# A change to a kernel

A Trainium2 kernel in raw Bass. Each change is traced through the code before it is run; then its result is given, and at the end why.

## The inputs

From the reference program:

~~~python
kernel_name = 'mk_pixart_resid_d1_seqx_r8_e7ac68'
~~~

The reference program's inputs, by name, type and shape:

~~~text
x: float32 [32, 128, 128]
ctx_1024: float32 [32, 128, 128]
condB_pt: float32 [32]
_lenS2: int32 [32]
L0_xcond_W_a: float32 [128, 128]
L0_xcond_W_c: float32 [128, 256]
L0_ffn_W_gate: float32 [128, 8]
L0_ffn_W_in: float32 [8, 128, 512]
L0_ffn_b_in: float32 [8, 512]
L0_ffn_W_out: float32 [8, 512, 128]
L0_ffn_b_out: float32 [8, 128]
~~~

## The kernel

This version passes the check below. Parts that the changes do not touch are left out, as marked.

~~~python
import numpy as np
import concourse.bass as bass
from concourse import mybir
from contextlib import ExitStack
F32 = mybir.dt.float32
F32R = mybir.dt.float32r
# ... lines 7 to 12 stand in the diff
P = 128
NB = 32
GB = 4
NG = NB // GB
NH = 2
HB = NB // NH
HG = NG // NH
E = 8
K = 2
M = 512
MC = M // P
ST = (HB * P * K + E * (P - 1)) // P
T = NH * ST
ROW = 132
# ... lines 27 to 29 left out
UN = 4
WCH = 1024
EPS = 1e-5
WINDOW = 16.0
DEV_POW = 128.0
# ... lines 35 to 41 stand in the diff
        def sem(name):
            return es.enter_context(nc.semaphore(name))
        bank = [es.enter_context(nc.psum_tensor(f"bank{i}", [P, 512], F32)) for i in range(8)]
# ... lines 45 to 56 stand in the diff
        tilei = sb("tilei", [P, ST])
        filler = sb("filler", [P, ROW])
        wa, wc = sb("wa", [P, P]), sb("wc", [P, 2 * P])
        waT, wcT = sb("waT", [P, P]), sb("wcT", [P, 2, P])
# ... lines 61 to 79 stand in the diff
        encT, Gs, Vs = sb("encT", [P, GB, P]), sb("Gs", [P, GB, P]), sb("Vs", [P, 2, GB, P])
        nmax, ssum, rinv = sb("nmax", [P, 2, GB]), sb("ssum", [P, 2, GB]), sb("rinv", [P, 2, GB])
        ex, al, alT = sb("ex", [P, GB, P]), sb("al", [P, GB, P]), sb("alT", [P, GB, P])
# ... lines 83 to 89 stand in the diff
        m1, m2, k1, k2 = (sb(n, [P, HB]) for n in ("m1", "m2", "k1", "k2"))
        md, me, mw = (sb(n, [P, HB]) for n in ("md", "me", "mw"))
        wt = sb("wt", [P, K, NB])
# ... lines 93 to 96 left out
        ecmp, eraw = sb("ecmp", [P, ST, E]), sb("eraw", [P, ST])
        eidf, eidi = sb("eidf", [P, T]), sb("eidi", [P, T], I32)
        xin = [sb(f"xin{i}", [P, ROW]) for i in range(UN)]
        xhi = [sb(f"xhi{i}", [P, P], F32R) for i in range(2)]
# ... lines 101 to 117 stand in the diff
        s_yb = [sem(f"s_yb{a}") for a in range(2)]
        s_out = sem("s_out")
        s_cst, s_id, s_fil2 = sem("s_cst"), sem("s_id"), sem("s_fil2")
# ... lines 121 to 142 stand in the diff
            v = r + d
# ... lines 144 to 164 stand in the diff
                sp.dma_start(xs[:, bass.ds(GB * g, GB), :],
                             x[bass.ds(GB * g, GB)].rearrange("b q h -> q b h")).then_inc(s_x[a], 16)
            def load_ctx(k, a):
# ... lines 168 to 192 stand in the diff
                wait(sp, t_dst, t - UN + 1)
                sp.dma_start(xin[a][:, :], slots[bass.ds(t * P, P), :]).then_inc(s_xin[a], 16)
            sp.wait_ge(s_scat[0], 16 * K * HB)
# ... lines 196 to 212 left out
            ev = eout.rearrange("(p n) d -> p n d", p=P)
# ... lines 214 to 222 left out
        @block.gpsimd
        def _(pool):
            g = nc.gpsimd
# ... lines 226 to 231 stand in the diff
            g.affine_select(out=ident[:, :], in_=ident[:, :], compare_op=ALU.not_equal, fill=1.0,
                            base=0, pattern=[[-1, P]], channel_multiplier=1).then_inc(s_id, 1)
            g.affine_select(out=tri[:, :], in_=tri[:, :], compare_op=ALU.is_gt, fill=0.0,
                            base=0, pattern=[[1, P]], channel_multiplier=-1).then_inc(s_id, 1)
            g.memset(neg[:, :], -1e9).then_inc(s_cst, 1)
            g.memset(ones_b[:, :], 1.0).then_inc(s_cst, 1)
            g.memset(ones8[:, :], 1.0).then_inc(s_cst, 1)
# ... lines 239 to 241 left out
            g.memset(filler[:, 0:P], 0.0).then_inc(s_fil2, 1)
            g.memset(filler[:, P:ROW], SKIP).then_inc(s_fil2, 1)
            g.iota(rows[:, :, TOKEN], [[K, NB]], base=0, channel_multiplier=K * NB,
                   allow_small_or_imprecise_dtypes=True).then_inc(s_cst, 1)
            g.memset(rows[:, :, SECOND + 1:ROW], 0.0).then_inc(s_cst, 1)
            def rstd(mv, ve, rs, a, s_mv, s_ve, s_rs, n):
                pool.wait_ge(s_mv, n)
# ... lines 249 to 303 stand in the diff
                    return
                t = UN * kk + a
                pool.wait_ge(t_y, t + 1)
                pool.wait_ge(t_dst, t + 1)
                wait(pool, s_idle, t)
# ... lines 309 to 417 stand in the diff
                    act.wait_ge(t_xT, t + 1)
                    wait(act, t_up, t - 1)
                    sc.activation(xhi[a % 2][:, :], p_xT[:, 0:P], ACT.Copy).then_inc(t_xhi, 1)
            act.wait_ge(t_xT, 1)
            sc.activation(xhi[0][:, :], p_xT[:, 0:P], ACT.Copy).then_inc(t_xhi, 1)
# ... lines 423 to 431 left out
        def _(dve):
# ... lines 433 to 436 left out
            v.tensor_scalar(w_lo[:, :], ptc[:, :], -WINDOW, 0.0, ALU.add, ALU.max).then_inc(s_w1, 1)
            v.tensor_scalar(dist[:, :], idx[:, :], ptc[:, :], None, ALU.subtract).then_inc(s_w1, 1)
            dve.wait_ge(s_w1, 3)
            v.tensor_scalar(w_hi[:, :], ptc[:, :], WINDOW, lenf[:, :], ALU.add, ALU.min).then_inc(s_w2, 1)
            v.tensor_tensor(dist2[:, :], dist[:, :], dist[:, :], ALU.mult).then_inc(s_w3, 1)
            v.tensor_scalar(below[:, :], idx[:, :], w_lo[:, :], None, ALU.is_lt).then_inc(s_w2, 1)
# ... lines 443 to 455 stand in the diff
            def normalise(dstf, src, mv, rs, a, s_rs, s_done, n):
                dve.wait_ge(s_rs, n)
                for b in range(GB):
                    ins = v.tensor_scalar(dstf(b), src(b), mv[:, a, b, 0:1], rs[:, a, b:b + 1], ALU.subtract, ALU.mult)
                ins.then_inc(s_done, 1)
            def xsrc(g):
                return lambda b: xs[:, bass.ds(GB * g + b, 1), :].squeeze(1) if not isinstance(g, int) else xs[:, GB * g + b, :]
            def stats1(kk, a):
# ... lines 464 to 519 stand in the diff
                step(k, 0)
                step(k, 1)
            links = [0]
            def link(ins):
                links[0] += 1
                ins.then_inc(s_r, 1)
                dve.wait_ge(s_r, links[0])
            def wide(ap):
# ... lines 528 to 534 stand in the diff
                def first_of(src, m, k, oh):
                    link(v.tensor_reduce(m[:, :], src, AX, ALU.max))
                    link(v.tensor_tensor(r1[:, :, :], src, wide(m[:, :]), ALU.is_equal))
                    link(v.tensor_tensor(r2[:, :, :], r1[:, :, :], rev, ALU.mult))
# ... lines 539 to 546 left out
            def place(h):
# ... lines 548 to 572 left out
                v.tensor_tensor(wt[:, 1, n], me[:, :], wt[:, 0, n], ALU.mult).then_inc(s_route, 1)
# ... lines 574 to 576 left out
            step(3, 1)
            step(4, 0)
            step(4, 1)
# ... lines 580 to 608 stand in the diff
            def lo_x(t, a):
# ... lines 610 to 615 stand in the diff
                g = 2 * k + a
                dve.wait_ge(s_yb[a], 16 * (k + 1))
                for j in range(K):
                    if j:
                        dve.wait_ge(s_f1, g + 1)
                    for b in range(GB):
                        xa = xs[:, bass.ds(GB * g + b, 1), :].squeeze(1)
                        ins = v.scalar_tensor_tensor(xa, yb[:, a, K * b + j, :], wt[:, j, bass.ds(GB * g + b, 1)], xa,
# ... lines 624 to 629 left out
        def _(pe):
            mm, tr = nc.tensor.matmul, nc.tensor.transpose
# ... lines 632 to 637 left out
            def transpose4(dst_p, src, s):
                for b in range(GB):
# ... lines 640 to 698 stand in the diff
                    ins.then_inc(q["gate"], 1)
            def rank(h):
                pe.wait_ge(s_cnt, h + 1)
                pe.wait_ge(q["logc"], (HG + 1, NG)[h])
# ... lines 703 to 706 left out
                for n in range(HB):
                    ins = mm(p_cnt, ones_b[:, :], cnt[:, n, :], start=n == 0, stop=n == HB - 1)
# ... lines 709 to 716 left out
            step(3, 1)
            step(4, 0)
            step(4, 1)
# ... lines 720 to 743 stand in the diff
                kk, a, ok = live(k, r, 1, T, UN)
                if ok:
                    x_transpose(UN * kk + a, kk, a)
# ... lines 747 to 767 stand in the diff
    import numpy as _np
    import concourse.bacc as _bacc
    from concourse import mybir as _mybir
    from concourse.bass_utils import run_bass_kernel_spmd as _run
    ins = dict(x=x, ctx=ctx_1024, pt=condB_pt, lens=_lenS2, w_a=L0_xcond_W_a, w_c=L0_xcond_W_c, w_gate=L0_ffn_W_gate,
               w_in=L0_ffn_W_in, b_in=L0_ffn_b_in, w_out=L0_ffn_W_out, b_out=L0_ffn_b_out)
# ... lines 774 to 783 left out
~~~

## The check

Each version is built for the chip and then run in the instruction-level simulator with its race detector on. The run must end, and the outputs must be finite and agree with the reference within bounds. A version can fail by a data race, a semaphore race, a deadlock, NaN or inf, wrong values, a read of memory that it has not written, or a refusal by the build. The simulator fills memory that was never written with NaN and refuses most reads of bytes that still belong to an earlier tile.

## Change 1, to the kernel above

~~~diff
--- before.py
+++ after.py
@@ -7,6 +7,7 @@
 BF16 = mybir.dt.bfloat16
 I32 = mybir.dt.int32
 U32 = mybir.dt.uint32
+U8 = mybir.dt.uint8
 ALU = mybir.AluOpType
 ACT = mybir.ActivationFunctionType
 AX = mybir.AxisListType.X
@@ -35,7 +36,8 @@
 def build(nc, x, ctx_in, pt, lens, w_a, w_c, w_gate, w_in, b_in, w_out, b_out, out):
     slots = nc.dram_tensor("slots", [T * P, ROW], F32, kind="Internal").ap()
     eout = nc.dram_tensor("eout", [NROWS, P], F32, kind="Internal").ap()
-    win_d = nc.dram_tensor("win_d", [NB, 2 * P], F32, kind="Internal").ap()
+    mask_d = nc.dram_tensor("mask_d", [NB, P], U8, kind="Internal").ap()
+    gauss_d = nc.dram_tensor("gauss_d", [NB, P], F32, kind="Internal").ap()
     with ExitStack() as es:
         def sb(name, shape, dt=F32):
             return es.enter_context(nc.sbuf_tensor(name, shape, dt))
@@ -45,12 +47,12 @@
         p_encT = p_G = bank[0]
         p_xnT, p_V, p_log, p_S, p_alT, p_O, p_xmT = bank[1], bank[2], bank[3], bank[4], bank[5], bank[6], bank[7]
         p_rank, p_cnt = bank[3][:, 128:256], bank[3][:, 256:256 + E]
-        p_H, p_hT, p_xT, p_Y = [bank[0], bank[1]], [bank[4], bank[5]], bank[7], bank[6]
+        p_H, p_hT, p_xT, p_Y = [bank[0], bank[1]], [bank[4], bank[5]], bank[7], [bank[6], bank[2]]
         ident = sb("ident", [P, P])
         tri = sb("tri", [P, P], BF16)
         ones_b = sb("ones_b", [P, P], BF16)
         neg = sb("neg", [P, 512])
-        mhalf, epsc = sb("mhalf", [P, GB]), sb("epsc", [P, GB])
+        mhalf, epsc, mone = sb("mhalf", [P, GB]), sb("epsc", [P, GB]), sb("mone", [P, GB])
         revidx = sb("revidx", [P, E])
         caps = sb("caps", [P, 16])
         ones8 = sb("ones8", [P, E])
@@ -61,19 +63,20 @@
         wg = sb("wg", [P, E])
         wraw = sb("wraw", [P, 2, WCH])
         wi_hi, wi_lo = sb("wi_hi", [P, E * M], F32R), sb("wi_lo", [P, E * M], F32R)
-        wo_hi, wo_lo = sb("wo_hi", [P, E * M], F32R), sb("wo_lo", [P, E * M], F32R)
+        wo = sb("wo", [P, E * M])
         binb, boutb = sb("binb", [P, E * M]), sb("boutb", [P, E * P])
         ptc, lenc, lenf = sb("ptc", [NB, 1]), sb("lenc", [NB, 1], I32), sb("lenf", [NB, 1])
         idx = sb("idx", [NB, P])
         w_lo, w_hi = sb("w_lo", [NB, 1]), sb("w_hi", [NB, 1])
         below, dist, dist2 = sb("below", [NB, P]), sb("dist", [NB, P]), sb("dist2", [NB, P])
         above = sb("above", [NB, P])
-        winall = sb("winall", [NB, 2 * P])
+        mask, gauss = sb("mask", [NB, P], U8), sb("gauss", [NB, P])
         xs = sb("xs", [P, NB, P])
         enc = sb("enc", [P, 2, GB, P])
-        win = sb("win", [P, 2, GB, 2, P])
+        mk, gs = sb("mk", [P, 2, GB, P], U8), sb("gs", [P, 2, GB, P])
         st1, mv1 = sb("st1", [P, 2, GB, 6]), sb("mv1", [P, 2, GB, 2])
         ve1, rs1 = sb("ve1", [P, 2, GB]), sb("rs1", [P, 2, GB])
+        mr1, nb1 = sb("mr1", [P, 2, GB]), sb("nb1", [P, 2, GB])
         st2, mv2 = sb("st2", [P, 2, GB, 6]), sb("mv2", [P, 2, GB, 2])
         ve2, rs2 = sb("ve2", [P, 2, GB]), sb("rs2", [P, 2, GB])
         xn, xnT = sb("xn", [P, 2, GB, P]), sb("xnT", [P, 2, GB, P])
@@ -83,7 +86,7 @@
         xm, xmT = sb("xm", [P, 2, GB, P]), sb("xmT", [P, GB, P])
         rows = sb("rows", [P, NB, ROW])
         logits = sb("logits", [P, NB, E])
-        idle_v, idle_p = sb("idle_v", [1, 1]), sb("idle_p", [1, 1])
+        idle_v, idle_p = sb("idle_v", [1, 4]), sb("idle_p", [1, 1])
         r1, r2, r3 = (sb(n, [P, HB, E]) for n in ("r1", "r2", "r3"))
         oh1, oh2 = sb("oh1", [P, HB, E]), sb("oh2", [P, HB, E])
         cnt = sb("cnt", [P, HB, E], BF16)
@@ -101,17 +104,17 @@
         xlo = [sb(f"xlo{i}", [P, P], F32R) for i in range(2)]
         pre = [sb(f"pre{i}", [P, M]) for i in range(2)]
         hid = [sb(f"hid{i}", [P, M]) for i in range(2)]
-        hhi = [sb(f"hhi{i}", [P, M], F32R) for i in range(2)]
-        hlo = [sb(f"hlo{i}", [P, M], F32R) for i in range(2)]
+        hT = [sb(f"hT{i}", [P, M]) for i in range(2)]
         ys = [sb(f"ys{i}", [P, P]) for i in range(UN)]
         dst = [sb(f"dst{i}", [P, 1], U32) for i in range(UN)]
         yb = wraw[:, :, :].rearrange("p a (n d) -> p a n d", d=P)
-        s_par, s_wt, s_win, s_wst = sem("s_par"), sem("s_wt"), sem("s_win"), sem("s_wst")
+        s_par, s_win, s_wst, s_wo = sem("s_par"), sem("s_win"), sem("s_wst"), sem("s_wo")
         s_x = [sem(f"s_x{a}") for a in range(2)]
         s_enc = [sem(f"s_enc{a}") for a in range(2)]
         s_winb = [sem(f"s_winb{a}") for a in range(2)]
         s_wraw = [sem(f"s_wraw{a}") for a in range(2)]
-        s_bias, s_fill = sem("s_bias"), sem("s_fill")
+        s_bias = sem("s_bias")
+        s_fill = [sem(f"s_fill{h}") for h in range(NH)]
         s_scat = [sem(f"s_scat{h}") for h in range(NH)]
         s_xin = [sem(f"s_xin{a}") for a in range(UN)]
         s_yst = [sem(f"s_yst{a}") for a in range(UN)]
@@ -121,22 +124,22 @@
         s_w1, s_w2, s_w3, s_g = sem("s_w1"), sem("s_w2"), sem("s_w3"), sem("s_g")
         s_wT, s_wTc = sem("s_wT"), sem("s_wTc")
         s_whi, s_wlo = sem("s_whi"), sem("s_wlo")
-        names = ("st1 mv1 ve1 rs1 xn st2 mv2 ve2 rs2 xm row Tenc encc Txn xnc G Gc V Vc S msk nmx exp rinv al "
+        names = ("st1 mv1 ve1 rs1 mr1 nb1 xn st2 mv2 ve2 rs2 xm row Tenc encc Txn xnc G Gc V Vc S msk nmx exp rinv al "
                  "Tal alc O tanh x1 Txm xmc gate logc").split()
         q = {n: sem("q_" + n) for n in names}
         s_sec, s_cnt, s_rank = sem("s_sec"), sem("s_cnt"), sem("s_rank")
         s_r, s_ra, s_rp, s_route = sem("s_r"), sem("s_ra"), sem("s_rp"), sem("s_route")
         t_xT, t_xhi, t_xlo, t_up, t_pre, t_gelu = (sem("t_" + n) for n in "xT xhi xlo up pre gelu".split())
-        t_hT, t_hhi, t_hlo, t_down, t_y, t_dst = (sem("t_" + n) for n in "hT hhi hlo down y dst".split())
-        s_idle = sem("s_idle")
+        t_hT, t_hc, t_down, t_y, t_dst = (sem("t_" + n) for n in "hT hc down y dst".split())
+        s_idle, s_rows = sem("s_idle"), sem("s_rows")
         s_f1, s_f2 = sem("s_f1"), sem("s_f2")
         block = es.enter_context(nc.Block())
         def wait(eng, s, value):
             if not (isinstance(value, int) and value <= 0):
                 eng.wait_ge(s, value)
-        def apart(eng):
+        def apart(eng, cell=0):
             if eng is nc.vector:
-                nc.vector.memset(idle_v[:, :], 0.0)
+                nc.vector.memset(idle_v[:, cell:cell + 1], 0.0)
             else:
                 nc.gpsimd.tensor_tensor(idle_p[:, :], mhalf[0:1, 0:1], mhalf[0:1, 0:1], ALU.add).then_inc(s_idle, 1)
         def live(k, r, d, n, u):
@@ -144,21 +147,18 @@
             kk, rr = k + v // u, v % u
             return kk, rr, (not isinstance(kk, int)) or 0 <= kk * u + rr < n
         def tile_loop(eng, step):
-            for r in range(UN):
-                step(0, r)
-            with eng.Fori(1, (T - 2) // UN) as k:
-                for r in range(UN):
-                    step(k, r)
-            for u in range((T - 2) // UN * UN, T + 3):
+            turns = (T - 2 * UN) // UN
+            for u in range(2 * UN - 1):
+                step(u // UN, u % UN)
+            with eng.Fori(1, 1 + turns) as k:
+                for r in range(UN - 1, 2 * UN - 1):
+                    step(k + r // UN, r % UN)
+            for u in range(2 * UN - 1 + turns * UN, T + 3):
                 step(u // UN, u % UN)
         @block.sync
         def _(sp):
             sp.dma_start(ptc[:, :], pt.rearrange("(b o) -> b o", o=1)).then_inc(s_win, 16)
             sp.dma_start(lenc[:, :], lens.rearrange("(b o) -> b o", o=1)).then_inc(s_win, 16)
-            sp.dma_start(xs[:, 0:GB, :], x[0:GB].rearrange("b q h -> q b h")).then_inc(s_x[0], 16)
-            sp.dma_start(wa[:, :], w_a).then_inc(s_par, 16)
-            sp.dma_start(wc[:, :], w_c).then_inc(s_par, 16)
-            sp.dma_start(wg[:, :], w_gate).then_inc(s_par, 16)
             def load_x(k, a):
                 g = 2 * k + a
                 wait(sp, s_x[a], 16 * k)
@@ -168,25 +168,57 @@
                 g = 2 * k + a
                 wait(sp, q["Tenc"], g - 1)
                 sp.dma_start(enc[:, a], ctx_in[bass.ds(GB * g, GB)].rearrange("b l h -> l b h")).then_inc(s_enc[a], 16)
+            def load_window(k, a):
+                g = 2 * k + a
                 wait(sp, q["al"], g - 1)
-                sp.dma_start(win[:, a].rearrange("p b t l -> p (b t l)"),
-                             win_d[bass.ds(GB * g, GB), :].rearrange("b l -> (b l)").partition_broadcast(P)
+                sp.dma_start(mk[:, a].rearrange("p b l -> p (b l)"),
+                             mask_d[bass.ds(GB * g, GB), :].rearrange("b l -> (b l)").partition_broadcast(P)
                              ).then_inc(s_winb[a], 16)
+                sp.dma_start(gs[:, a].rearrange("p b l -> p (b l)"),
+                             gauss_d[bass.ds(GB * g, GB), :].rearrange("b l -> (b l)").partition_broadcast(P)
+                             ).then_inc(s_winb[a], 16)
+            def copy_rows(k, a):
+                g = 2 * k + a
+                sp.wait_ge(q["xm"], g + 1)
+                sp.dma_start(rows[:, bass.ds(GB * g, GB), 0:P], xm[:, a]).then_inc(s_rows, 16)
+                sp.wait_ge(s_rows, 16 * (g + 1))
+            load_x(0, 0)
+            load_ctx(0, 0)
+            sp.dma_start(wa[:, :], w_a).then_inc(s_par, 16)
+            sp.dma_start(wc[:, :], w_c).then_inc(s_par, 16)
+            sp.dma_start(wg[:, :], w_gate).then_inc(s_par, 16)
             load_x(0, 1)
             sp.wait_ge(s_g, 2)
-            sp.dma_start(win_d, winall[:, :]).then_inc(s_wst, 16)
-            sp.wait_ge(s_wst, 16)
-            load_ctx(0, 0)
+            sp.dma_start(mask_d, mask[:, :]).then_inc(s_wst, 16)
+            sp.dma_start(gauss_d, gauss[:, :]).then_inc(s_wst, 16)
+            sp.wait_ge(s_wst, 32)
+            load_window(0, 0)
+            load_ctx(0, 1)
             load_x(1, 0)
-            load_ctx(0, 1)
-            with sp.Fori(1, NG // 2 - 1) as k:
-                load_x(k, 1)
-                load_ctx(k, 0)
-                load_x(k + 1, 0)
-                load_ctx(k, 1)
-            load_x(NG // 2 - 1, 1)
-            load_ctx(NG // 2 - 1, 0)
-            load_ctx(NG // 2 - 1, 1)
+            load_window(0, 1)
+            load_x(1, 1)
+            load_ctx(1, 0)
+            load_x(2, 0)
+            load_window(1, 0)
+            def step(k, r):
+                kk, a, ok = live(k, r, 1, NG, 2)
+                if ok:
+                    load_ctx(kk, a)
+                kk, a, ok = live(k, r, 1, NG, 2)
+                if ok:
+                    load_window(kk, a)
+                kk, a, ok = live(k, r, -2, NG, 2)
+                if ok:
+                    copy_rows(kk, a)
+                kk, a, ok = live(k, r, 3, NG, 2)
+                if ok:
+                    load_x(kk, a)
+            step(1, 0)
+            with sp.Fori(1, 2) as k:
+                step(k, 1)
+                step(k + 1, 0)
+            for st in range(5, NG + 2):
+                step(st // 2, st % 2)
             def load_tile(k, a):
                 t = UN * k + a
                 wait(sp, t_xT, t - UN + 1)
@@ -226,6 +258,7 @@
             g.iota(idx[:, :], [[1, P]], base=0, channel_multiplier=0, allow_small_or_imprecise_dtypes=True).then_inc(s_cst, 1)
             g.memset(mhalf[:, :], -0.5).then_inc(s_cst, 1)
             g.memset(epsc[:, :], EPS).then_inc(s_cst, 1)
+            g.memset(mone[:, :], -1.0).then_inc(s_cst, 1)
             g.memset(ident[:, :], 0.0).then_inc(s_id, 1)
             g.memset(tri[:, :], 1.0).then_inc(s_id, 1)
             pool.wait_ge(s_id, 2)
@@ -249,55 +282,52 @@
                 g.tensor_tensor(ve[:, a], mv[:, a, :, 1], epsc[:, :], ALU.add).then_inc(s_ve, 1)
                 pool.wait_ge(s_ve, n)
                 g.tensor_tensor(rs[:, a], ve[:, a], mhalf[:, :], ALU.pow).then_inc(s_rs, 1)
+            def rstd1(kk, a):
+                n = 2 * kk + a + 1
+                rstd(mv1, ve1, rs1, a, q["mv1"], q["ve1"], q["rs1"], n)
+                pool.wait_ge(q["rs1"], n)
+                g.tensor_tensor(mr1[:, a], mv1[:, a, :, 0], rs1[:, a], ALU.mult).then_inc(q["mr1"], 1)
+                pool.wait_ge(q["mr1"], n)
+                g.tensor_tensor(nb1[:, a], mr1[:, a], mone[:, :], ALU.mult).then_inc(q["nb1"], 1)
             def step(k, r):
-                s = 2 * k + r
                 kk, a, ok = live(k, r, -2, NG, 2)
                 if ok:
-                    gg = 2 * kk + a
-                    rstd(mv2, ve2, rs2, a, q["mv2"], q["ve2"], q["rs2"], gg + 1)
-                kk, a, ok = live(k, r, 1, NG, 2)
-                if ok:
-                    rstd(mv1, ve1, rs1, a, q["mv1"], q["ve1"], q["rs1"], 2 * kk + a + 1)
-                kk, a, ok = live(k, r, -2, NG, 2)
-                if ok:
-                    gg = 2 * kk + a
-                    pool.wait_ge(q["xm"], gg + 1)
-                    g.tensor_copy(rows[:, bass.ds(GB * gg, GB), 0:P], xm[:, a]).then_inc(q["row"], 1)
-            def split(i):
-                a, hi, lo = i % 2, wi_hi, wi_lo
-                if i >= E * M // WCH:
-                    hi, lo = wo_hi, wo_lo
-                c = i % (E * M // WCH) * WCH
-                pool.wait_ge(s_wraw[a], 16 * (i // 2 + 1))
-                g.tensor_copy(hi[:, c:c + WCH], wraw[:, a, :]).then_inc(s_whi, 1)
+                    rstd(mv2, ve2, rs2, a, q["mv2"], q["ve2"], q["rs2"], 2 * kk + a + 1)
+                kk, a, ok = live(k, r, 2, NG, 2)
+                if ok:
+                    rstd1(kk, a)
+            def split(k, a):
+                i = 2 * k + a
+                pool.wait_ge(s_wraw[a], 16 * (k + 1))
+                hi = wi_hi[:, bass.ds(i * WCH, WCH)]
+                g.tensor_copy(hi, wraw[:, a, :]).then_inc(s_whi, 1)
                 pool.wait_ge(s_whi, i + 1)
-                g.tensor_tensor(lo[:, c:c + WCH], wraw[:, a, :], hi[:, c:c + WCH].bitcast(F32), ALU.subtract).then_inc(s_wlo, 1)
+                g.tensor_tensor(wi_lo[:, bass.ds(i * WCH, WCH)], wraw[:, a, :], hi.bitcast(F32), ALU.subtract).then_inc(s_wlo, 1)
             def scatter(h, n0, n1):
                 for n in range(n0, n1):
                     for j in range(K):
                         g.indirect_dma_start(slots, bass.IndirectOffsetOnAxis(ap=slot[:, j, n:n + 1], axis=0),
                                              rows[:, n, :], None).then_inc(s_scat[h], 16)
-            rstd(mv1, ve1, rs1, 0, q["mv1"], q["ve1"], q["rs1"], 1)
+            rstd1(0, 0)
+            rstd1(0, 1)
             step(0, 0)
             step(0, 1)
-            for i in range(2 * E * M // WCH // 2):
-                split(i)
             with pool.Fori(1, 3) as k:
                 step(k, 0)
+                split(k - 1, 0)
                 step(k, 1)
+                split(k - 1, 1)
             step(3, 0)
-            pool.wait_ge(s_fill, 32)
+            pool.wait_ge(s_fill[0], 16)
             pool.wait_ge(s_route, 1)
-            pool.wait_ge(q["row"], HG)
+            pool.wait_ge(s_rows, 16 * HG)
             for i, (k, r) in enumerate(((3, 1), (4, 0), (4, 1))):
-                scatter(0, 3 * i, 3 * i + 3)
+                scatter(0, 2 * i, 2 * i + 2)
                 step(k, r)
-            scatter(0, 9, HB)
-            for i in range(2 * E * M // WCH // 2, 2 * E * M // WCH):
-                split(i)
+            scatter(0, 6, HB)
+            pool.wait_ge(s_fill[1], 16)
             pool.wait_ge(s_route, 2)
-            pool.wait_ge(q["row"], NG)
-            scatter(1, HB, NB)
+            pool.wait_ge(s_rows, 16 * NG)
             def store_y(k, r):
                 kk, a, ok = live(k, r, -3, T, UN)
                 if not ok:
@@ -309,109 +339,110 @@
                 apart(nc.gpsimd)
                 g.indirect_dma_start(eout, bass.IndirectOffsetOnAxis(ap=dst[a][:, :], axis=0), ys[a][:, :], None,
                                      bounds_check=NROWS - 1, oob_is_err=False).then_inc(s_yst[a], 16)
-            tile_loop(pool, store_y)
+            for i in range(HB):
+                scatter(1, HB + i, HB + i + 1)
+                for t in (2 * i, 2 * i + 1):
+                    store_y((t + 3) // UN, (t + 3) % UN)
+            t0 = 2 * HB
+            turns = (T - t0) // UN
+            with pool.Fori(t0 // UN, t0 // UN + turns) as k:
+                for r in range(UN):
+                    store_y(k + (r + 3) // UN, (r + 3) % UN)
+            for t in range(t0 + turns * UN, T):
+                store_y((t + 3) // UN, (t + 3) % UN)
         @block.scalar
         def _(act):
             sc = nc.scalar
             def load_w(i):
-                a = i % 2
+                a, n = i % 2, WCH // M
                 if i >= 2:
                     act.wait_ge(s_wlo, i - 1)
-                    act.wait_ge(s_wraw[a], 16 * (i // 2))
-                dst_w = wraw[:, a, :]
-                n = WCH // M
-                e0 = i % (E // n) * n
-                if i < E // n:
-                    act.dma_start(dst_w.rearrange("p (e m) -> p e m", e=n),
-                                  w_in[e0:e0 + n].rearrange("e d m -> d e m")).then_inc(s_wraw[a], 16)
-                else:
-                    act.dma_start(dst_w.rearrange("p (ec d) -> p ec d", d=P),
-                                  w_out[e0:e0 + n].rearrange("e (c m) d -> m (e c) d", m=P)).then_inc(s_wraw[a], 16)
-            load_w(0)
-            load_w(1)
+                act.dma_start(wraw[:, a, :].rearrange("p (e m) -> p e m", e=n),
+                              w_in[i * n:(i + 1) * n].rearrange("e d m -> d e m")).then_inc(s_wraw[a], 16)
+            def fill(h):
+                act.dma_start(slots.rearrange("(h p j) d -> h p j d", h=NH, p=P)[h],
+                              filler[:, :].unsqueeze(1).to_broadcast([P, ST, ROW])).then_inc(s_fill[h], 16)
             act.wait_ge(s_w3, 1)
-            sc.activation(winall[:, P:2 * P], dist2[:, :], ACT.Exp, scale=-1.0 / DEV_POW).then_inc(s_g, 1)
-            act.wait_ge(s_fil2, 2)
-            sl = slots.rearrange("(p j) d -> p j d", p=P)
-            for h in range(2):
-                act.dma_start(sl[:, ST * h:ST * (h + 1), :],
-                              filler[:, :].unsqueeze(1).to_broadcast([P, ST, ROW])).then_inc(s_fill, 16)
-            act.dma_start(binb[:, :], b_in.rearrange("e m -> (e m)").partition_broadcast(P)).then_inc(s_bias, 16)
-            act.dma_start(boutb[:, :], b_out.rearrange("e m -> (e m)").partition_broadcast(P)).then_inc(s_bias, 16)
+            sc.activation(gauss[:, :], dist2[:, :], ACT.Exp, scale=-1.0 / DEV_POW).then_inc(s_g, 1)
             act.wait_ge(s_wT, 3)
             for c in range(3):
                 sc.activation(waT[:, :] if c == 0 else wcT[:, c - 1, :], bank[1][:, c * P:(c + 1) * P],
                               ACT.Copy).then_inc(s_wTc, 1)
-            def evac(dst_ap, src, s_in, s_done, n, s_free=None, v=0):
+            def evac(dst_ap, src, s_in, s_done, n):
                 act.wait_ge(s_in, n)
-                if s_free is not None:
-                    wait(act, s_free, v)
                 sc.activation(dst_ap, src.rearrange("p (b c) -> p b c", b=GB), ACT.Copy).then_inc(s_done, 1)
+            def norm1(kk, a):
+                g = 2 * kk + a
+                act.wait_ge(q["nb1"], g + 1)
+                for b in range(GB):
+                    ins = sc.activation(xn[:, a, b, :], xs[:, bass.ds(GB * g + b, 1), :].squeeze(1), ACT.Identity,
+                                        scale=rs1[:, a, b:b + 1], bias=nb1[:, a, b:b + 1])
+                ins.then_inc(q["xn"], 1)
             def step(k, r):
-                kk, a, ok = live(k, r, -2, NG, 2)
-                if ok:
-                    gg = 2 * kk + a
-                    act.wait_ge(q["O"], gg + 1)
+                k0, a0, ok0 = live(k, r, 0, NG, 2)
+                k1, a1, ok1 = live(k, r, -1, NG, 2)
+                k2, a2, ok2 = live(k, r, -2, NG, 2)
+                kn, an, okn = live(k, r, 1, NG, 2)
+                g0, g1, g2 = 2 * k0 + a0, 2 * k1 + a1, 2 * k2 + a2
+                if ok0:
+                    evac(encT[:, :, :], p_encT[:, :], q["Tenc"], q["encc"], g0 + 1)
+                    evac(xnT[:, a0], p_xnT[:, :], q["Txn"], q["xnc"], g0 + 1)
+                    evac(Gs[:, :, :], p_G[:, :], q["G"], q["Gc"], g0 + 1)
+                    evac(Vs[:, a0], p_V[:, :], q["V"], q["Vc"], g0 + 1)
+                if ok1:
+                    evac(alT[:, :, :], p_alT[:, :], q["Tal"], q["alc"], g1 + 1)
+                if okn:
+                    norm1(kn, an)
+                if ok1:
+                    act.wait_ge(q["O"], g1 + 1)
                     sc.activation(p_O[:, :], p_O[:, :], ACT.Tanh).then_inc(q["tanh"], 1)
-                kk, a, ok = live(k, r, 0, NG, 2)
-                if ok:
-                    gg = 2 * kk + a
-                    evac(encT[:, :, :], p_encT[:, :], q["Tenc"], q["encc"], gg + 1, q["V"], gg)
-                kk, a, ok = live(k, r, -1, NG, 2)
-                if ok:
-                    gg = 2 * kk + a
-                    act.wait_ge(q["nmx"], gg + 1)
-                    wait(act, q["al"], gg)
+                if ok2:
+                    evac(xmT[:, :, :], p_xmT[:, :], q["Txm"], q["xmc"], g2 + 1)
+                if ok0:
+                    act.wait_ge(q["nmx"], g0 + 1)
                     for b in range(GB):
-                        ins = sc.activation(ex[:, b, :], p_S[:, b * P:(b + 1) * P], ACT.Exp, bias=nmax[:, a, b:b + 1],
-                                            accum_out=ssum[:, a, b:b + 1])
+                        ins = sc.activation(ex[:, b, :], p_S[:, b * P:(b + 1) * P], ACT.Exp, bias=nmax[:, a0, b:b + 1],
+                                            accum_out=ssum[:, a0, b:b + 1])
                     ins.then_inc(q["exp"], 1)
-                kk, a, ok = live(k, r, 0, NG, 2)
-                if ok:
-                    gg = 2 * kk + a
-                    evac(xnT[:, a], p_xnT[:, :], q["Txn"], q["xnc"], gg + 1, q["O"], gg - 1)
-                    evac(Gs[:, :, :], p_G[:, :], q["G"], q["Gc"], gg + 1, q["S"], gg)
-                    evac(Vs[:, a], p_V[:, :], q["V"], q["Vc"], gg + 1, q["O"], gg - 1)
-                kk, a, ok = live(k, r, -1, NG, 2)
-                if ok:
-                    gg = 2 * kk + a
-                    evac(alT[:, :, :], p_alT[:, :], q["Tal"], q["alc"], gg + 1, q["O"], gg)
-                kk, a, ok = live(k, r, -2, NG, 2)
-                if ok:
-                    gg = 2 * kk + a
-                    evac(xmT[:, :, :], p_xmT[:, :], q["Txm"], q["xmc"], gg + 1, q["gate"], gg)
-                    act.wait_ge(q["gate"], gg + 1)
-                    sc.activation(logits[:, bass.ds(GB * gg, GB), :],
+                if ok2:
+                    act.wait_ge(q["gate"], g2 + 1)
+                    sc.activation(logits[:, bass.ds(GB * g2, GB), :],
                                   p_log[:, 0:GB * E].rearrange("p (b e) -> p b e", b=GB), ACT.Copy).then_inc(q["logc"], 1)
-            pieces = 2 * E * M // WCH
+            def gate_exp(h):
+                act.wait_ge(s_ra, h + 1)
+                sc.activation(me[:, :], md[:, :], ACT.Exp).then_inc(s_rp, 1)
+            norm1(0, 0)
             step(0, 0)
+            act.wait_ge(s_fil2, 2)
+            load_w(0)
+            load_w(1)
+            fill(0)
             step(0, 1)
-            for i in range(2, pieces // 2):
-                load_w(i)
+            act.dma_start(wo[:, :].rearrange("p (ec d) -> p ec d", d=P),
+                          w_out.rearrange("e (c m) d -> m (e c) d", m=P)).then_inc(s_wo, 16)
             with act.Fori(1, 3) as k:
                 step(k, 0)
                 step(k, 1)
-            def gate_exp(h):
-                act.wait_ge(s_ra, h + 1)
-                sc.activation(me[:, :], md[:, :], ACT.Exp).then_inc(s_rp, 1)
-            for k in (3, 4):
-                step(k, 0)
-                if k == 3:
-                    gate_exp(0)
-                step(k, 1)
+            load_w(2)
+            load_w(3)
+            fill(1)
+            act.dma_start(binb[:, :], b_in.rearrange("e m -> (e m)").partition_broadcast(P)).then_inc(s_bias, 16)
+            act.dma_start(boutb[:, :], b_out.rearrange("e m -> (e m)").partition_broadcast(P)).then_inc(s_bias, 16)
+            step(3, 0)
+            gate_exp(0)
+            step(3, 1)
+            step(4, 0)
+            step(4, 1)
             gate_exp(1)
-            for i in range(pieces // 2, pieces):
-                load_w(i)
             def tile_step(k, r):
                 kk, a, ok = live(k, r, -1, T, UN)
                 if ok:
                     t = UN * kk + a
                     act.wait_ge(t_pre, t + 1)
-                    wait(act, t_hT, t - 1)
                     sc.activation(hid[a % 2][:, :], pre[a % 2][:, :], ACT.Gelu).then_inc(t_gelu, 1)
                     act.wait_ge(t_hT, t + 1)
                     wait(act, t_down, t - 1)
-                    sc.activation(hhi[a % 2][:, :], p_hT[a % 2][:, :], ACT.Copy).then_inc(t_hhi, 1)
+                    sc.activation(hT[a % 2][:, :], p_hT[a % 2][:, :], ACT.Copy).then_inc(t_hc, 1)
                 kk, a, ok = live(k, r, 1, T, UN)
                 if ok:
                     t = UN * kk + a
@@ -443,13 +474,13 @@
             dve.wait_ge(s_w2, 2)
             v.tensor_scalar(above[:, :], idx[:, :], w_hi[:, :], None, ALU.is_gt).then_inc(s_w2, 1)
             dve.wait_ge(s_w2, 3)
-            v.tensor_tensor(winall[:, 0:P], above[:, :], below[:, :], ALU.max).then_inc(s_g, 1)
+            v.tensor_tensor(mask[:, :], above[:, :], below[:, :], ALU.max).then_inc(s_g, 1)
             def stats(src, st, mv, a, s_st, s_mv, n):
                 for b in range(GB):
                     ins = v.bn_stats(st[:, a, b, :], src(b))
                 ins.then_inc(s_st, 1)
                 dve.wait_ge(s_st, n)
-                apart(nc.vector)
+                apart(nc.vector, 2 if st is st1 else 3)
                 for b in range(GB):
                     ins = v.bn_aggr(mv[:, a, b, :], st[:, a, b, :])
                 ins.then_inc(s_mv, 1)
@@ -464,56 +495,43 @@
                 g = 2 * kk + a
                 dve.wait_ge(s_x[a], 16 * (kk + 1))
                 stats(xsrc(g), st1, mv1, a, q["st1"], q["mv1"], g + 1)
-            def norm1(kk, a):
-                g = 2 * kk + a
-                wait(dve, q["Txn"], g - 1)
-                normalise(lambda b: xn[:, a, b, :], xsrc(g), mv1, rs1, a, q["rs1"], q["xn"], g + 1)
             def step(k, r):
-                kk, a, ok = live(k, r, -1, NG, 2)
-                if ok:
-                    g = 2 * kk + a
-                    dve.wait_ge(q["S"], g + 1)
-                    dve.wait_ge(s_winb[a], 16 * (kk + 1))
-                    apart(nc.vector)
-                    sv = p_S[:, :].rearrange("p (b l) -> p b l", b=GB)
-                    v.copy_predicated(sv, win[:, a, :, 0, :].bitcast(I32), neg[:, :].rearrange("p (b l) -> p b l", b=GB)
-                                      ).then_inc(q["msk"], 1)
-                    dve.wait_ge(q["msk"], g + 1)
-                    v.tensor_reduce(nmax[:, a, :], sv, AX, ALU.max, negate=True).then_inc(q["nmx"], 1)
-                kk, a, ok = live(k, r, -2, NG, 2)
-                if ok:
-                    g = 2 * kk + a
-                    dve.wait_ge(q["tanh"], g + 1)
-                    v.tensor_tensor(xs[:, bass.ds(GB * g, GB), :], p_O[:, :].rearrange("p (b h) -> p b h", b=GB),
-                                    xs[:, bass.ds(GB * g, GB), :], ALU.add).then_inc(q["x1"], 1)
-                    dve.wait_ge(q["x1"], g + 1)
-                    apart(nc.vector)
-                    stats(xsrc(g), st2, mv2, a, q["st2"], q["mv2"], g + 1)
-                kk, a, ok = live(k, r, -1, NG, 2)
-                if ok:
-                    g = 2 * kk + a
-                    dve.wait_ge(q["exp"], g + 1)
-                    v.reciprocal(rinv[:, a, :], ssum[:, a, :]).then_inc(q["rinv"], 1)
-                    dve.wait_ge(q["rinv"], g + 1)
-                    wait(dve, q["Tal"], g)
+                k0, a0, ok0 = live(k, r, 0, NG, 2)
+                k1, a1, ok1 = live(k, r, -1, NG, 2)
+                k2, a2, ok2 = live(k, r, -2, NG, 2)
+                kn, an, okn = live(k, r, 2, NG, 2)
+                g0, g1, g2 = 2 * k0 + a0, 2 * k1 + a1, 2 * k2 + a2
+                if ok2:
+                    dve.wait_ge(q["tanh"], g2 + 1)
+                    v.tensor_tensor(xs[:, bass.ds(GB * g2, GB), :], p_O[:, :].rearrange("p (b h) -> p b h", b=GB),
+                                    xs[:, bass.ds(GB * g2, GB), :], ALU.add).then_inc(q["x1"], 1)
+                    dve.wait_ge(q["x1"], g2 + 1)
+                    apart(nc.vector, 0)
+                    stats(xsrc(g2), st2, mv2, a2, q["st2"], q["mv2"], g2 + 1)
+                if ok1:
+                    dve.wait_ge(q["exp"], g1 + 1)
+                    v.reciprocal(rinv[:, a1, :], ssum[:, a1, :]).then_inc(q["rinv"], 1)
+                    dve.wait_ge(q["rinv"], g1 + 1)
                     for b in range(GB):
-                        ins = v.scalar_tensor_tensor(al[:, b, :], ex[:, b, :], rinv[:, a, b:b + 1], win[:, a, b, 1, :],
+                        ins = v.scalar_tensor_tensor(al[:, b, :], ex[:, b, :], rinv[:, a1, b:b + 1], gs[:, a1, b, :],
                                                      ALU.mult, ALU.mult)
                     ins.then_inc(q["al"], 1)
-                kk, a, ok = live(k, r, 1, NG, 2)
-                if ok:
-                    stats1(kk, a)
-                kk, a, ok = live(k, r, -2, NG, 2)
-                if ok:
-                    g = 2 * kk + a
-                    wait(dve, q["row"], g)
-                    wait(dve, q["Txm"], g)
-                    normalise(lambda b: xm[:, a, b, :], xsrc(g), mv2, rs2, a, q["rs2"], q["xm"], g + 1)
-                kk, a, ok = live(k, r, 1, NG, 2)
-                if ok:
-                    norm1(kk, a)
+                if ok2:
+                    if isinstance(g2, int):
+                        wait(dve, s_rows, 16 * (g2 - 1))
+                    normalise(lambda b: xm[:, a2, b, :], xsrc(g2), mv2, rs2, a2, q["rs2"], q["xm"], g2 + 1)
+                if ok0:
+                    dve.wait_ge(q["S"], g0 + 1)
+                    dve.wait_ge(s_winb[a0], 32 * (k0 + 1))
+                    apart(nc.vector, 1)
+                    sv = p_S[:, :].rearrange("p (b l) -> p b l", b=GB)
+                    v.copy_predicated(sv, mk[:, a0], neg[:, :].rearrange("p (b l) -> p b l", b=GB)).then_inc(q["msk"], 1)
+                    dve.wait_ge(q["msk"], g0 + 1)
+                    v.tensor_reduce(nmax[:, a0, :], sv, AX, ALU.max, negate=True).then_inc(q["nmx"], 1)
+                if okn:
+                    stats1(kn, an)
             stats1(0, 0)
-            norm1(0, 0)
+            stats1(0, 1)
             step(0, 0)
             step(0, 1)
             with dve.Fori(1, 3) as k:
@@ -528,7 +546,7 @@
                 return ap.unsqueeze(2).to_broadcast([P, HB, E])
             def route(h):
                 dve.wait_ge(q["logc"], HG * (h + 1))
-                dve.wait_ge(s_cst, 11)
+                dve.wait_ge(s_cst, 12)
                 n = slice(HB * h, HB * (h + 1))
                 lg = logits[:, n, :]
                 rev = revidx[:, :].unsqueeze(1).to_broadcast([P, HB, E])
@@ -580,29 +598,26 @@
             route(1)
             place(1)
             def tile_step(k, r):
+                kk, a, ok = live(k, r, 0, T, UN)
+                if ok:
+                    dve.reg_load(expert[a], eidi[0:1, bass.ds(UN * kk + a, 1)])
                 kk, a, ok = live(k, r, -3, T, UN)
                 if ok:
                     t = UN * kk + a
+                    wait(dve, s_yst[a], 16 * kk)
                     dve.wait_ge(s_xin[a], 16 * (kk + 1))
-                    wait(dve, s_yst[a], 16 * kk)
                     v.tensor_scalar(dst[a][:, :], xin[a][:, SECOND:SECOND + 1], eidf[:, bass.ds(t, 1)],
                                     xin[a][:, TOKEN:TOKEN + 1], ALU.is_equal, ALU.add).then_inc(t_dst, 1)
-                    ev = dve.value_load(eidi[0:1, bass.ds(t, 1)], min_val=0, max_val=E - 1)
+                    ev = dve.snap(expert[a], min_val=0, max_val=E - 1)
                     dve.wait_ge(t_down, t + 1)
-                    v.tensor_tensor(ys[a][:, :], p_Y[:, 0:P], boutb[:, bass.ds(ev * P, P)], ALU.add).then_inc(t_y, 1)
+                    v.tensor_tensor(ys[a][:, :], p_Y[a % 2][:, 0:P], boutb[:, bass.ds(ev * P, P)], ALU.add).then_inc(t_y, 1)
                 kk, a, ok = live(k, r, 0, T, UN)
                 if ok:
                     t = UN * kk + a
-                    ev = dve.value_load(eidi[0:1, bass.ds(t, 1)], min_val=0, max_val=E - 1)
+                    ev = dve.snap(expert[a], min_val=0, max_val=E - 1)
                     dve.wait_ge(t_up, t + 1)
                     wait(dve, t_gelu, t - 1)
                     v.tensor_tensor(pre[a % 2][:, :], p_H[a % 2][:, :], binb[:, bass.ds(ev * M, M)], ALU.add).then_inc(t_pre, 1)
-                kk, a, ok = live(k, r, -1, T, UN)
-                if ok:
-                    t = UN * kk + a
-                    dve.wait_ge(t_hhi, t + 1)
-                    v.tensor_tensor(hlo[a % 2][:, :], p_hT[a % 2][:, :], hhi[a % 2][:, :].bitcast(F32),
-                                    ALU.subtract).then_inc(t_hlo, 1)
                 kk, a, ok = live(k, r, 1, T, UN)
                 if ok:
                     lo_x(UN * kk + a, a)
@@ -610,6 +625,7 @@
                 dve.wait_ge(t_xhi, t + 1)
                 v.tensor_tensor(xlo[a % 2][:, :], p_xT[:, 0:P], xhi[a % 2][:, :].bitcast(F32), ALU.subtract).then_inc(t_xlo, 1)
             dve.wait_ge(s_bias, 32)
+            expert = [dve.alloc_register(f"expert{a}") for a in range(UN)]
             lo_x(0, 0)
             tile_loop(dve, tile_step)
             def combine(k, a):
@@ -640,59 +656,43 @@
                     ins = tr(dst_p[:, b * P:(b + 1) * P], src[:, b, :], ident[:, :])
                 ins.then_inc(s, 1)
             def step(k, r):
-                kk, a, ok = live(k, r, 0, NG, 2)
-                if ok:
-                    g = 2 * kk + a
-                    pe.wait_ge(s_enc[a], 16 * (kk + 1))
-                    wait(pe, q["Gc"], g)
-                    transpose4(p_encT, enc[:, a], q["Tenc"])
-                    pe.wait_ge(q["xn"], g + 1)
-                    wait(pe, q["xnc"], g)
-                    transpose4(p_xnT, xn[:, a], q["Txn"])
-                    pe.wait_ge(q["encc"], g + 1)
+                k0, a0, ok0 = live(k, r, 0, NG, 2)
+                k1, a1, ok1 = live(k, r, -1, NG, 2)
+                k2, a2, ok2 = live(k, r, -2, NG, 2)
+                g0, g1, g2 = 2 * k0 + a0, 2 * k1 + a1, 2 * k2 + a2
+                if ok0:
+                    pe.wait_ge(s_enc[a0], 16 * (k0 + 1))
+                    transpose4(p_encT, enc[:, a0], q["Tenc"])
+                    pe.wait_ge(q["xn"], g0 + 1)
+                    transpose4(p_xnT, xn[:, a0], q["Txn"])
+                    pe.wait_ge(q["encc"], g0 + 1)
                     mm(p_G[:, :], waT[:, :], encT[:, :, :].rearrange("p b l -> p (b l)"), start=True, stop=True).then_inc(q["G"], 1)
-                    wait(pe, q["Vc"], g)
+                    wait(pe, q["Vc"], g0)
                     for b in range(GB):
                         ins = mm(p_V[:, b * P:(b + 1) * P], encT[:, b, :], wcT[:, 0, :], start=True, stop=True)
                     ins.then_inc(q["V"], 1)
-                kk, a, ok = live(k, r, -1, NG, 2)
-                if ok:
-                    g = 2 * kk + a
-                    pe.wait_ge(q["al"], g + 1)
-                    wait(pe, q["alc"], g)
+                if ok1:
+                    pe.wait_ge(q["al"], g1 + 1)
                     transpose4(p_alT, al, q["Tal"])
-                kk, a, ok = live(k, r, 0, NG, 2)
-                if ok:
-                    g = 2 * kk + a
-                    pe.wait_ge(q["xnc"], g + 1)
-                    pe.wait_ge(q["Gc"], g + 1)
-                    wait(pe, q["exp"], g)
+                if ok0:
+                    pe.wait_ge(q["xnc"], g0 + 1)
+                    pe.wait_ge(q["Gc"], g0 + 1)
                     for b in range(GB):
-                        ins = mm(p_S[:, b * P:(b + 1) * P], xnT[:, a, b, :], Gs[:, b, :], start=True, stop=True)
+                        ins = mm(p_S[:, b * P:(b + 1) * P], xnT[:, a0, b, :], Gs[:, b, :], start=True, stop=True)
                     ins.then_inc(q["S"], 1)
-                kk, a, ok = live(k, r, -2, NG, 2)
-                if ok:
-                    g = 2 * kk + a
-                    pe.wait_ge(q["xm"], g + 1)
-                    wait(pe, q["xmc"], g)
-                    transpose4(p_xmT, xm[:, a], q["Txm"])
-                kk, a, ok = live(k, r, -1, NG, 2)
-                if ok:
-                    g = 2 * kk + a
-                    pe.wait_ge(q["alc"], g + 1)
-                    pe.wait_ge(q["Vc"], g + 1)
-                    wait(pe, q["x1"], g)
+                if ok1:
+                    pe.wait_ge(q["alc"], g1 + 1)
+                    pe.wait_ge(q["Vc"], g1 + 1)
                     for b in range(GB):
                         o = p_O[:, b * P:(b + 1) * P]
-                        mm(o, xnT[:, a, b, :], wcT[:, 1, :], start=True, stop=False)
-                        ins = mm(o, alT[:, b, :], Vs[:, a, b, :], start=False, stop=True)
+                        mm(o, xnT[:, a1, b, :], wcT[:, 1, :], start=True, stop=False)
+                        ins = mm(o, alT[:, b, :], Vs[:, a1, b, :], start=False, stop=True)
                     ins.then_inc(q["O"], 1)
-                kk, a, ok = live(k, r, -2, NG, 2)
-                if ok:
-                    g = 2 * kk + a
-                    pe.wait_ge(q["xmc"], g + 1)
-                    wait(pe, q["logc"], g)
-                    if isinstance(g, int) and g == HG + 1:
+                if ok2:
+                    pe.wait_ge(q["xm"], g2 + 1)
+                    transpose4(p_xmT, xm[:, a2], q["Txm"])
+                    pe.wait_ge(q["xmc"], g2 + 1)
+                    if isinstance(g2, int) and g2 == HG + 1:
                         pe.wait_ge(s_route, 1)
                     for b in range(GB):
                         ins = mm(p_log[:, b * E:(b + 1) * E], xmT[:, b, :], wg[:, :], start=True, stop=True)
@@ -720,24 +720,25 @@
             rank(1)
             def x_transpose(t, kk, a):
                 pe.wait_ge(s_xin[a], 16 * (kk + 1))
-                wait(pe, t_xlo, t)
                 tr(p_xT[:, 0:P], xin[a][:, 0:P], ident[:, :]).then_inc(t_xT, 1)
+            expert = [pe.alloc_register(f"expert{a}") for a in range(UN)]
             def tile_step(k, r):
                 kk, a, ok = live(k, r, 0, T, UN)
                 if ok:
                     t = UN * kk + a
-                    ev = pe.value_load(eidi[0:1, bass.ds(t, 1)], min_val=0, max_val=E - 1)
+                    ev = pe.snap(expert[a], min_val=0, max_val=E - 1)
                     pe.wait_ge(t_xlo, t + 1)
-                    wait(pe, t_pre, t - 1)
                     h = p_H[a % 2][:, :]
                     mm(h, xhi[a % 2][:, :], wi_hi[:, bass.ds(ev * M, M)], start=True, stop=False)
-                    mm(h, xhi[a % 2][:, :], wi_lo[:, bass.ds(ev * M, M)], start=False, stop=False)
-                    mm(h, xlo[a % 2][:, :], wi_hi[:, bass.ds(ev * M, M)], start=False, stop=True).then_inc(t_up, 1)
+                    mm(h, xlo[a % 2][:, :], wi_hi[:, bass.ds(ev * M, M)], start=False, stop=False)
+                    mm(h, xhi[a % 2][:, :], wi_lo[:, bass.ds(ev * M, M)], start=False, stop=True).then_inc(t_up, 1)
+                kk, a, ok = live(k, r, 1, T, UN)
+                if ok:
+                    pe.reg_load(expert[a], eidi[0:1, bass.ds(UN * kk + a, 1)])
                 kk, a, ok = live(k, r, -1, T, UN)
                 if ok:
                     t = UN * kk + a
                     pe.wait_ge(t_gelu, t + 1)
-                    wait(pe, t_hlo, t - 1)
                     for c in range(MC):
                         ins = tr(p_hT[a % 2][:, c * P:(c + 1) * P], hid[a % 2][:, c * P:(c + 1) * P], ident[:, :])
                     ins.then_inc(t_hT, 1)
@@ -747,21 +748,19 @@
                 kk, a, ok = live(k, r, -2, T, UN)
                 if ok:
                     t = UN * kk + a
-                    ev = pe.value_load(eidi[0:1, bass.ds(t, 1)], min_val=0, max_val=E - 1)
-                    pe.wait_ge(t_hlo, t + 1)
-                    wait(pe, t_y, t)
-                    y = p_Y[:, 0:P]
+                    ev = pe.snap(expert[a], min_val=0, max_val=E - 1)
+                    pe.wait_ge(t_hc, t + 1)
                     for c in range(MC):
-                        hh, hl = hhi[a % 2][:, c * P:(c + 1) * P], hlo[a % 2][:, c * P:(c + 1) * P]
-                        mm(y, hh, wo_hi[:, bass.ds(ev * M + c * P, P)], start=c == 0, stop=False)
-                        mm(y, hh, wo_lo[:, bass.ds(ev * M + c * P, P)], start=False, stop=False)
-                        ins = mm(y, hl, wo_hi[:, bass.ds(ev * M + c * P, P)], start=False, stop=c == MC - 1)
+                        ins = mm(p_Y[a % 2][:, 0:P], hT[a % 2][:, c * P:(c + 1) * P], wo[:, bass.ds(ev * M + c * P, P)],
+                                 start=c == 0, stop=c == MC - 1)
                     ins.then_inc(t_down, 1)
-            pe.wait_ge(s_wlo, 2 * E * M // WCH)
+            pe.wait_ge(s_wlo, E * M // WCH)
+            pe.wait_ge(s_wo, 16)
             pe.wait_ge(q["Gc"], NG)
             pe.wait_ge(q["x1"], NG)
             pe.wait_ge(q["xmc"], NG)
             x_transpose(0, 0, 0)
+            pe.reg_load(expert[0], eidi[0:1, 0:1])
             tile_loop(pe, tile_step)
 def kernel(x, ctx_1024, condB_pt, _lenS2, L0_xcond_W_a, L0_xcond_W_c, L0_ffn_W_gate, L0_ffn_W_in, L0_ffn_b_in,
            L0_ffn_W_out, L0_ffn_b_out):
~~~

### Trace

1. Hunks in order.
- Window split: `mask_d`/`gauss_d`, `mk` (U8) and `gs` replace `win`; `s_winb` takes two DMAs per group.
- `p_Y` becomes banks 6 and 2. `wo` and `hT` become plain F32, so the low parts and their semaphores go.
- `mr1`, `nb1`, `mone` are added; norm1 moves from DVE to ACT.
- `s_fill` is split per half. `s_rows` replaces `q["row"]`; the row copy moves from Pool to an SP DMA.
- `tile_loop` gets new bounds.
- SP steps are reordered around `load_window` and `copy_rows`.
- Pool: `split(k, a)` now sits inside `pool.Fori(1, 3)`; scatter(1) interleaves with `store_y`.
- ACT: `load_w` covers only four pieces, two early and two after `act.Fori(1, 3)`.
- DVE: mask and max move to offset 0, stats1 to +2, and many waits go.
- PE: many waits go, and expert registers replace `value_load`.

2. SP order. Groups x0 to x4, ctx0 to ctx2 and windows 0 to 2 are preloaded. `step(1, 0)` is s=2: ctx 3, window 3, copy_rows 0, x 5. The loop covers s=3 and 4, the tail s=5 to 9. Window 3 waits `al` >= 2, from DVE step 2, whose inputs (x4, window 2) are already issued. Copy_rows(0) waits `xm` >= 1, also DVE step 2. SP does not block itself.

3. Does `xm` get overwritten under copy_rows, given that the `s_rows` wait exists only when `g2` is an int? In the DVE loop the writes that matter are g2=2 (s=4) and g2=3 (s=5). Before s=4, DVE did stats1(5), which waits for x5; SP issued x5 after `sp.wait_ge(s_rows, 16 * (g + 1))` for g=0. At s=5 the same chain runs through x6 and copy_rows(1). Ordered.

4. `s_winb`: both DMAs add 16 and the reader waits `32 * (k0 + 1)`. The next load into that half waits `al` >= g-1, which follows the earlier read. The Trainium skill says in its DMA page that only the full increment means all data landed, and the full total is what is awaited.

5. PE waits removed in phase 1.
- encT over G: PE waited `Gc` in the previous step before S.
- S over the previous S: `al` of g1 is awaited earlier in the step, and `al` follows `exp`.
- O over the previous O: DVE does x1(s-2) before al(s-1), and PE waits that `al`.
- log: ACT does logc(g2-1) before xmc(g2), which PE awaits.
Each is reached by another wait.

6. Tile phase. At PE step u, `t_xlo` >= u+1 means DVE has passed lo_x(u), issued in its step u-1 after y(u-4) and pre(u-1). VectorE is strict FIFO, and that covers `p_Y`, `p_H` and `p_xT`. Rewriting `p_hT` for t=u-1 follows PE's `t_hc` >= u-2 wait in step u-1. Bank 2 held V; PE waited `Vc` >= 8 at g1=7.

7. `tile_loop`: T=78, turns=(78-8)//4=17. Prologue u=0..6, loop u=7..74, tail 75..80. Registers rotate by t%4 and are used at most three steps after load. Pool tail: i=0..15 stores t=0..31, then 11 turns give 32..75, then 76 and 77. All 78 are covered.

8. Weight pieces: E*M/WCH = 4096/1024 = 4. `split(k - 1, 0)` in Pool's loop gives i=0 at k=1 and i=2 at k=2. Split i=2 does `pool.wait_ge(s_wraw[a], 16 * (k + 1))` with k=1, a=0: `s_wraw[0]` >= 32. Who supplies the second 16? Only `load_w(2)`; `load_w(0)` gave the first.

9. Where is `load_w(2)` on ACT? It follows `with act.Fori(1, 3) as k: step(k, 0); step(k, 1)`, that is after ACT steps s=2, 3, 4, 5. Does ACT step 5 need anything from Pool after split i=2? At s=5, g2=3, and ACT runs `evac(xmT..., q["Txm"], q["xmc"], g2 + 1)`: it waits `Txm` >= 4.

10. Backwards from there. PE raises `Txm` to 4 after `pe.wait_ge(q["xm"], g2 + 1)`, `xm` >= 4. DVE raises `xm` to 4 in `normalise(... mv2, rs2 ..., g2 + 1)`, whose first line waits `rs2` >= 4. Pool raises `rs2` once per step: `rstd(mv2, ..., 2 * kk + a + 1)` at offset -2. Steps s=2, 3, 4 give 1, 2, 3; the fourth comes from s=5, `step(2, 1)`.

11. Pool's order at k=2 is `step(2, 0)`, `split(1, 0)`, `step(2, 1)`, `split(1, 1)`. So `step(2, 1)` stands behind split i=2, which waits for `load_w(2)`.
The cycle: Pool split i=2 → ACT `load_w(2)` → ACT step 5 `Txm` >= 4 → PE `xm` >= 4 → DVE `rs2` >= 4 → Pool `step(2, 1)` → Pool split i=2.

12. Could another path break the cycle? `load_w(0)` and `load_w(1)` precede the loop and raise the two `s_wraw` semaphores to 16 each; `load_w(2)` is the only later printed increment of `s_wraw[0]`. The loop's second bound is exclusive, since the code continues with step(3, ...). ACT runs its queue in order and cannot reach the DMA early. Split i=0 at k=1 is satisfied, its load coming after ACT `step(0, 0)`, so execution does reach k=2.

13. Before that point, is anything fatal? ACT's norm1 at s=5 needs nb1(6), from Pool step 4, which precedes split i=2. Fill half 0 is awaited before scatter 0 and half 1 before scatter 1; `place` is left out, so which rows each half hits is not visible. Neither precedes the cycle as a certain fault.

14. Forecast: removed buffer waits are covered transitively, but Pool, ACT, PE and DVE wait on one another in the second loop trip, on every schedule. The kernel should stall with Pool at `s_wraw[0]` >= 32 holding 16.

Verdict before the run: it deadlocks (chance of passing: 4 in 100).

### Result

The version deadlocked.

~~~text
DeadlockException: Deadlock detected!
simulate(): machine quiescent with 42 timeline(s) still parked — deadlock:
  core 0 I-1138: parked on SemWait { wait: SyncWait { sync_type: semaphore, id: 171, ant_name: Some("q_Txm"), wait_mode: sem_ge_reg, wait_value: None, wait_reg: Some("Activation_tmp_1018") }, receive_overhead_ns: 8 }
  core 0 I-123: parked on SemWait { wait: SyncWait { sync_type: semaphore, id: 150, ant_name: Some("q_xm"), wait_mode: sem_ge_imm, wait_value: Some(4), wait_reg: None }, receive_overhead_ns: 0 }
  core 0 I-1657: parked on SemWait { wait: SyncWait { sync_type: semaphore, id: 149, ant_name: Some("q_rs2"), wait_mode: sem_ge_reg, wait_value: None, wait_reg: Some("DVE_tmp_1524") }, receive_overhead_ns: 7 }
[cut]
~~~

## Trying a fix

Step 11 found this cycle: ACT I-1138 waits on `q_Txm`, I-123 on `q_xm` >= 4, and DVE I-1657 on `q_rs2`. Pool's wait is beyond the cut. `load_w(2)` and `load_w(3)` must precede ACT step 5 but follow step 3, allowing splits 0 and 1 to finish.

~~~diff
--- before.py
+++ after.py
@@ -421,9 +421,11 @@
             act.dma_start(wo[:, :].rearrange("p (ec d) -> p ec d", d=P),
                           w_out.rearrange("e (c m) d -> m (e c) d", m=P)).then_inc(s_wo, 16)
-            with act.Fori(1, 3) as k:
+            with act.Fori(1, 2) as k:
                 step(k, 0)
                 step(k, 1)
             load_w(2)
             load_w(3)
+            step(2, 0)
+            step(2, 1)
             fill(1)
             act.dma_start(binb[:, :], b_in.rearrange("e m -> (e m)").partition_broadcast(P)).then_inc(s_bias, 16)
~~~

ACT now issues both loads after step 3. Their waits, `s_wlo` >= 1 and >= 2, need Pool steps 2 and 3 and splits 0 and 1, none needing ACT step 4. Pool then gets `s_wraw` >= 32 and reaches `step(2, 1)`. ACT still runs steps 2 to 5 once each. The main risk is a hidden race or slot-layout fault in the tile phase, which the deadlock kept from running. Chance of passing: 80 in 100.

The patched version failed with a data race.

~~~text
PsumBankConflict: PSUM bank conflict (core 0): PE WRITE(bank2) and the earlier DVE READ(bank2) both use PSUM bank 2, partitions 0-31, and nothing orders them: the earlier instruction is DVE instruction #638 and engine PE is only synchronized with DVE instructions through #636. Two engines may not access one 2048-byte PSUM bank within the same 32-partition quadrant at the same time, reads included and whether or not their bytes overlap (here partitions 0-127 on DVE and 0-127 on PE): the bank is one single-ported RAM per partition and the hardware does not arbitrate. On trn2 the NEFF runs to completion and NRT reports TRAINIUM_NC_ERROR_TYPE_PSUM_COLLISION (NRT_EXEC_COMPLETED_WITH_ERR, code 1004), a colliding read can return corrupted data and a colliding Activation or DVE write is mostly dropped; measured for every pairing of a PE write, an Activation read or write and a DVE read or write in one block, clean across quadrants and across banks. Order the two with a semaphore wait, or put them on different banks. (neuron-cc's scheduler fences such pairs, in a pass concourse does not run; 
~~~

### A second try, on top of the first

The first fault is gone: the run passed the load cycle, and a fault it hid now shows. PE writes bank 2 after unordered DVE read #638; PE is synchronized through #636. Step 6's `t_xlo` argument ends with tile 77, as `T` is 78. At PE step 79, down(77) rewrites `p_Y[1]`, last read by y(75) in DVE step 78. `t_gelu` >= 78 covers only pre(77), in DVE step 77; the dst and y operations of tile 75 follow. That fits #636, #637 and #638. The change removed `wait(pe, t_y, t)` when it doubled `p_Y`. The repair must order down(t) after y(t-2), so `t_y` >= t-1, directly at the write. Down(76) already follows y(74) through `t_gelu`; the printed `p_hT` and `pre` reuses stay covered in the tail.

~~~diff
--- before.py
+++ after.py
@@ -753,4 +753,5 @@
                     ev = pe.snap(expert[a], min_val=0, max_val=E - 1)
                     pe.wait_ge(t_hc, t + 1)
+                    wait(pe, t_y, t - 1)
                     for c in range(MC):
                         ins = mm(p_Y[a % 2][:, 0:P], hT[a % 2][:, c * P:(c + 1) * P], wo[:, bass.ds(ev * M + c * P, P)],
~~~

Down(77) now waits for `t_y` >= 76, the completed read y(75). Earlier tiles already had that order through `t_xlo` or `t_gelu`, so the wait adds no cycle: y(t-2) needs only down(t-2), which precedes down(t). Tiles 0 and 1 skip the wait, and loop values are positive. What remains is a fault in the left-out combine code or a value mismatch, both unlikely so late in the run. Chance of passing: 88 in 100.

The patched version passed the check.

The run shows both faults cured, though not on a chip: the loads no longer stand behind a wait that needs them, and y(75) precedes down(77). "I-123 on `q_xm` >= 4" is not in that cycle: with an immediate 4 it fits SP's `copy_rows`. The first try's bounds on the loads are too strict: `load_w(2)` needs only split 0 and may stand right after step 2, and `load_w(3)` must follow step 3 but need only precede step 6, since split 3 stands behind Pool's `step(2, 1)`. ACT's second trip is unrolled; the `t_y` wait repeats existing order before tile 77. The second try's "y(t-2) needs only down(t-2)" is too short: y(t-2) also stands behind the `s_xin` and `s_yst` waits of its tile and behind earlier DVE work such as pre(t), but none of that needs down(t), so the wait still adds no cycle.

## Why change 1 failed

An engine's stream is in order, so an increment behind a wait that depends on it never comes; the code gives this. Before, Pool's and ACT's first pieces all stood before their loops. A chip would hang too; the hang page of the Trainium skill names unsatisfiable semaphore waits as a usual cause.

The second rule is its PSUM page's: two engines in one bank and quadrant need ordering. `wait(pe, t_y, t)` gave it.

The trace in hindsight. The forecast was right about the deadlock, by the real cause; steps 8 to 11 decided it.

Step 6 is false where "that covers `p_Y`": at u=79 no `t_xlo` or `t_gelu` wait is live on PE, and `t_hc` >= 78 does not order `y(75)` before the write. Step 14's "removed buffer waits are covered transitively" falls with it. The first try ran into that race once the deadlock was gone, and the patched version closes it.

Step 13 left `place` open; it is not printed, and the patched version passed with it as it stands.

To carry over. When buffered loads or their consumers are moved into, out of or past loops on different engines, list for each wait the trip that makes it and where the matching increment stands in the other engine's queue. When a buffer wait is dropped because another wait covers it, test the first and last tiles, where the covering wait may not be live.
